# Four normalized attention blocks, multi-head then full-channel, over eight images

A Trainium2 kernel in raw Bass, and a series of changes to it. Each change is traced through the code, then its result is given.

The kernel runs eight images through two multi-head and two full-channel attention layers. A `Plan` builds one list, `plan.order`, and every engine walks it and issues only its own part of each item, so the engines meet through counted semaphores. For the head layers, scalar takes each `k` and `q` projection out of PSUM, gpsimd splits it into an upper and a lower part, and sync writes both parts to `k_scratch` and `q_scratch` and reads them back as rows of `k_stack` and `q_stack`. Each stack has two halves, used by alternate groups, whose filler rows are preset to ones or zeros. Score tiles give row maxima, which `shift` places in `qs`; pairs then give the shifted scores for the exponential and the value products.

## The inputs

The reference program's inputs, by name, type and shape:

~~~text
x: float32 [8, 32, 32, 128]
L0_conv_gn_scale: float32 [128]
L0_conv_gn_bias: float32 [128]
L0_conv_w_qkv: float32 [128, 384]
L0_conv_w_out: float32 [128, 128]
L0_conv_b_out: float32 [128]
L1_conv_t: float32 [8]
L1_conv_gn_scale: float32 [128]
L1_conv_gn_bias: float32 [128]
L1_conv_w_qkv: float32 [128, 384]
L1_conv_b_qkv: float32 [384]
L1_conv_w_out: float32 [128, 128]
L1_conv_b_out: float32 [128]
L2_conv_ln_g: float32 [128]
L2_conv_ln_b: float32 [128]
L2_conv_Wq: float32 [128, 128]
L2_conv_bq: float32 [128]
L2_conv_Wk: float32 [128, 128]
L2_conv_bk: float32 [128]
L2_conv_Wv: float32 [128, 128]
L2_conv_bv: float32 [128]
L2_conv_Wp: float32 [128, 128]
L2_conv_bp: float32 [128]
L3_conv_gamma: float32 [128]
L3_conv_beta: float32 [128]
L3_conv_wq: float32 [128, 128]
L3_conv_bq: float32 [128]
L3_conv_wk: float32 [128, 128]
L3_conv_bk: float32 [128]
L3_conv_wv: float32 [128, 128]
L3_conv_bv: float32 [128]
L3_conv_wp: float32 [128, 128]
L3_conv_bp: float32 [128]
~~~

## The kernel

This version passes the check below. Parts that the changes do not touch are left out, as marked.

~~~python
from contextlib import ExitStack
import numpy as np
import concourse.bass as bass
from concourse import mybir
P = 128
IMAGES, TOKENS, CHANNELS = 8, 1024, 128
HEADS, HD = 8, 16
GROUP = 4
KT = TOKENS // P
HALF = TOKENS // 2
QT = KT // 2
LAYERS_WITH_HEADS = 2
HEAD_STAGES = [(0, 0), (0, 1)] + [s for i in range(IMAGES - 2) for s in ((1, i), (0, i + 2))] + [(1, 6), (1, 7)]
FULL_STAGES = [(2, 0), (2, 1)] + [s for i in range(IMAGES - 2) for s in ((3, i), (2, i + 2))] + [(3, 6), (3, 7)]
FULLS_AFTER = {4: 1, 6: 2, 8: 2, 10: 2, 12: 2, 14: 2, 15: 5}
ROUNDS_OF_STAGE = 4
STAGE_SLOTS = KT * ROUNDS_OF_STAGE
ROUNDS = ROUNDS_OF_STAGE * len(HEAD_STAGES)
SLOTS = KT * ROUNDS
TILES = GROUP * KT
PROB_RING = 3
BANKS = 7
SINGLES = {"head": {"work": (0, 1, 2, 3, 4, 5, 6), "exp": (0, 1, 2, 3, 4, 5, 6)}, "full": {"work": (0, 1, 2, 3, 4, 5, 6)}}
DOUBLES = {"head": ((0, 1), (1, 2), (2, 3), (3, 4), (4, 5), (5, 6)), "full": ((0, 1), (1, 2), (2, 3), (3, 4), (4, 5), (5, 6))}
SUMS = 8
HEAD_SCALE = float(HD) ** -0.5
FULL_SCALE = float(CHANNELS) ** -0.5
GN_EPS, LN_EPS = 1e-5, 1e-3
Q_PART = [0, 0, 1]
K_PART = [0, 1, 0]
PARTS = 2
PARTS_RING = 3
STACK = HD * len(Q_PART)
SHIFT = 2
SHIFTS = 2 * SHIFT
ROWS = P // 2
HEAD_PAIRS = HEADS // 2
STACK_COLUMNS = 2 * HEAD_PAIRS * TOKENS
F32, F32R = mybir.dt.float32, mybir.dt.float32r
ALU = mybir.AluOpType
ACT = mybir.ActivationFunctionType
AX_X = mybir.AxisListType.X
GN_STEPS, LN_STEPS = 9, 8
NO_BANK = ("stats", "apply", "lnstats0", "lnstats1", "lnapply0", "lnapply1")
SMALL = ("gn1", "gn2")
TAKEN_BY_ACT = ("in", "up", "back", "v", "k", "q")
PROJECTIONS = ("k0", "k1", "q0", "q1", "v0", "v1")
SPLIT = ("k0", "k1", "q0", "q1")
HALVES = PROJECTIONS + ("out0", "out1")
COLUMNS = HALVES + SMALL
NORM = ("stats", "", "gn1", "", "gn2", "", "apply")
NORM_FAST = ("stats", "gn1", "gn2", "apply")
def half_of(name):
    return int(name[-1]) if name[-1] in "01" else 0
def kind_of(name):
    return name if name in ("gn1", "gn2") else name.rstrip("01")
class Banks:
    def __init__(self):
        self.holders, self.last, self.count = [None] * BANKS, [-1] * BANKS, 0
    def take(self, choices, holder):
        chosen = min(choices, key=lambda banks: max(self.last[b] for b in banks))
        before = []
        for b in chosen:
            if self.holders[b] is not None and self.holders[b] not in before:
                before.append(self.holders[b])
            self.holders[b], self.last[b] = holder, self.count
        self.count += 1
        return chosen, before
# ... lines 69 to 81 left out
def part_of(item, part):
    return "full" if item[0] in ("scores", "turn", "pv") else "head" if item[0] == "values" else part
class Plan:
    FIRST_TILES = 40
# ... lines 86 to 111 left out
    def in_pairs(self, item):
        return (item[0] in ("pair", "scores", "turn") or
                item[0] == "chunk" and item[1] not in NO_BANK + SMALL and item not in self.narrow)
    def in_work(self, item):
        return (item[0] in ("tile", "shift") or item[0] == "chunk" and item[1] not in NO_BANK and
                not self.in_pairs(item))
    def put(self, beat, *items):
        self.extra.setdefault(beat, []).extend(items)
    def h(self, g, slot):
        return self.head_beat[g, 0] + slot
    def f(self, k, t):
        return self.full_beat[KT * k] + t
    def chain(self, beat, layer, image, names):
        for n in names:
            for m in n.split("+") if n else ():
                self.put(beat, ("chunk", m, layer, image))
            beat += 1
        return beat
    def project(self, beat, layer, image, names):
        end = self.chain(beat, layer, image, names)
        if layer < LAYERS_WITH_HEADS:
            g = self.head_index[layer, image]
            at = {}
            for n in names:
                for m in n.split("+") if n else ():
                    at[m] = beat
                beat += 1
            for c, n in enumerate(SPLIT):
                self.put(at[n] + 1, ("write", g, c))
                for piece in {"k1": ("k0",), "q0": ("q0",), "q1": ("k1", "q1")}.get(n, ()):
                    self.put(at[n] + 4, ("read", g, piece))
            self.available[g] = at["q1"]
        return end
    def place_chunks(self):
        h, f, put = self.h, self.f, self.put
        one = list(PROJECTIONS)
        two = ["k0+k1+q0+q1", "v0+v1"]
        ln = ["up", "lnstats0", "lnstats1", "lnapply0", "lnapply1", "back"]
        ln_fast = ["up", "lnstats0+lnstats1", "lnapply0+lnapply1", "back"]
        last = IMAGES - 1
        for i in range(IMAGES):
            g0, g1 = self.head_index[0, i], self.head_index[1, i]
            k2, k3 = self.full_index[2, i], self.full_index[3, i]
            if i == 1:
                self.chain(h(0, 1), 0, i, ["q1"])
                put(h(0, 2), ("write", 1, SPLIT.index("q1")))
                put(h(0, 3), ("read", 1, "k0"), ("read", 1, "q0"))
                put(h(0, 5), ("read", 1, "k1"), ("read", 1, "q1"))
                self.available[1] = h(0, 1)
            if i >= 2:
                at = h(g0 - 2, {2: 24, 3: 23, 4: 18}.get(i, 14))
                put(at - (12 if i == 2 else 5), ("load", i))
                at = self.chain(at, 0, i, ["in", "stats", "", "gn1", "", "gn2", ""])
                self.chain(at + (1 if i == 4 else 0), 0, i, ["apply"])
                self.project(h(g0 - 1, 1), 0, i, one)
            self.chain(h(g0, 28), 0, i, ["out0"])
            self.chain(h(g0 + 1, 4), 0, i, ["out1"])
            late = i in (0, last)
            self.chain(h(g0 + 1, 5 if i == 0 else 7), 1, i, NORM_FAST if late else NORM)
            if late:
                self.project(h(g1 - 1, 9 if i == 0 else 11), 1, i, one)
            elif g1 - 2 in FULLS_AFTER:
                self.project(h(g1 - 1, 0) - KT * FULLS_AFTER[g1 - 2] + 3, 1, i, ["k0", "k1", "q0", "q1", "v0+v1"])
            else:
                self.project(h(g1 - 1, 1), 1, i, one)
            self.chain(h(g1, 28), 1, i, ["out0"])
            if i == 0:
# ... lines 179 to 245 left out
    STACK_SLOTS = 11
    FULL_BEAT_WEIGHT = 1.1
    DUE_BEFORE = 3
    def first(self):
        order = [("load", 0), ("constants",), ("load", 1), ("merge",)]
        order += [("chunk", n, 0, 0) for n in ("in", *NORM_FAST)]
        for n in ("k0", "k1", "q0", "v0", "v1", "q1"):
            order.append(("chunk", n, 0, 0))
            if n in SPLIT:
                order.append(("write", 0, SPLIT.index(n)))
            if n == "q0":
                order += [("read", 0, "k0"), ("read", 0, "q0")]
            elif n == "q1":
                order += [("read", 0, "q1"), ("read", 0, "k1")]
        order += [("chunk", n, 0, 1) for n in ("in", "stats")] + [("biases",)]
        order += [("chunk", n, 0, 1) for n in NORM_FAST[1:]]
        tiles = sum(self.tiles_of(-1), [])
        at = 8
        order += tiles[:at]
        for n in ("k0", "k1", "q0", "v0", "v1"):
            order.append(("chunk", n, 0, 1))
            order += tiles[at:at + 4]
            at += 4
            if n in SPLIT:
                order.append(("write", 1, SPLIT.index(n)))
        return order + tiles[at:]
    def tiles_of(self, b):
        groups = []
        for r, n in self.tiles.get(b, []):
            groups.append([("tile", r, n)])
            if n == 3 and r > 0 and ("shift", r - 1) not in self.shifted:
                groups[-1].append(("shift", r - 1))
                self.shifted.add(groups[-1][-1])
        for r, n in self.tiles.get(b - 1, [])[-1:]:
            if n == TILES - 1 and ("shift", r) not in self.shifted:
                groups[:1] = [(groups[0] if groups else []) + [("shift", r)]]
                self.shifted.add(("shift", r))
        return groups
    PATTERNS = {0: "PCPV", 1: "TPCPV", 2: "TPCTPV", 3: "TPCTTPV", 4: "TPCTTPTV"}
    SHIFT_LAST = True
    HALVES_PATTERN = "TPTPCUTTV"
    CHUNK_PATTERNS = {0: "PPVC", 1: "TPPVC", 2: "TPTPVC", 3: "TPTPTVC", 4: "TPTCUTPTV"}
# ... lines 288 to 291 left out
        def take(count):
            taken = sum(groups[:count], [])
            del groups[:count]
            return taken
# ... lines 296 to 367 left out
    def full_values(self, n):
        return [("pv", n // 2, QT * (n % 2) + k) for k in range(QT)]
    def follows_full(self, u):
        b = self.head_beat[u // STAGE_SLOTS, u % STAGE_SLOTS]
        return b > 0 and self.beats[b - 1][0] == "full"
# ... lines 373 to 463 left out
    def taker(self, item):
        return "act" if item[0] == "chunk" and kind_of(item[1]) in TAKEN_BY_ACT else "dve"
def attention_blocks(nc, x, weights, vectors, averages, out):
    plan = Plan()
    with ExitStack() as ctx:
        def sb(name, shape, dt=F32):
            return ctx.enter_context(nc.sbuf_tensor(name, shape, dt))
        def psum(name, shape, dt=F32):
            return ctx.enter_context(nc.psum_tensor(name, shape, dt))
        def sem(name):
            return ctx.enter_context(nc.semaphore(name))
# ... lines 475 to 524 left out
        def w_of(layer, n):
            return w[:, (3 * layer + n) * P:(3 * layer + n + 1) * P]
        def w_out(layer, g=0):
            n = 12 + (2 * layer + g if layer < 2 else 2 + layer)
            return w[:, n * P:(n + 1) * P]
        def vec_of(layer, n):
            return vec[:, 5 * layer + n:5 * layer + n + 1]
        banks = psum("banks", [P, BANKS, HALF])
        outs = psum("outs", [P, HALF])
        k_scratch = nc.dram_tensor("k_scratch", [PARTS, HD, HEADS, 2, HALF], F32, kind="Internal").ap()
        q_scratch = nc.dram_tensor("q_scratch", [PARTS, HD, 2, HEADS, HALF], F32, kind="Internal").ap()
        averages_loaded = sem("averages_loaded")
        vectors_loaded = sem("vectors_loaded")
        weights_loaded = sem("weights_loaded")
        weights_merged = sem("weights_merged")
        qbias_ready = sem("qbias_ready")
        ones_ready = [sem("ones0_ready"), sem("ones1_ready")]
        zeros_ready = [sem("zeros0_ready"), sem("zeros1_ready")]
        exponents_ready = sem("exponents_ready")
        columns_ready = sem("columns_ready")
        value_bias = sem("value_bias")
        weights_turned = sem("weights_turned")
        products_ready = sem("products_ready")
        products_kept = sem("products_kept")
        biases_ready = sem("biases_ready")
        image_loaded = [sem("image0_loaded"), sem("image1_loaded")]
        bank_full = sem("bank_full")
# ... lines 552 to 554 left out
        rstd_ready = sem("rstd_ready")
        h_ready = sem("h_ready")
        skip_ready = sem("skip_ready")
        upper_ready = sem("upper_ready")
# ... lines 559 to 583 left out
        def taken(*chunk):
            item = chunk if chunk[0] == "shift" else ("chunk", *chunk)
            return taken_by[plan.taker(item)], plan.takes[item] + 1
        def bank_of(item):
            first, last = plan.banks[item][0], plan.banks[item][-1]
            if first == last:
                return banks[:, first, :]
            return banks[:, first:last + 1, :].rearrange("p a k -> p (a k)")
        def halves_of(t):
            first = plan.rows_first["pair", t]
            return first, 1 - first
        def tiles_of(half):
            return slice(QT * half, QT * (half + 1))
        def columns_of(half):
            return slice(HALF * half, HALF * (half + 1))
        def stack_half(i):
            return slice(STACK_COLUMNS // 2 * i, STACK_COLUMNS // 2 * (i + 1))
        def heads_of(r):
            return GROUP // 2 * (r // 2 % 2), r % 2, r // ROUNDS_OF_STAGE % 2
        def h_of(layer, i):
            return h1[:, i % 2, :] if layer == 1 else h[:, :]
        def normed_of(layer, i):
            return tmp_columns if layer == 3 else x0[:, i % 2, :]
        def loaded_image(i):
            return y2[:, 1, :, :] if i == 1 else tmp[:, :, :]
        def image_at(tensor, i):
            return tensor[i].rearrange("(p j) c -> p j c", j=KT)
        def full_stage(n):
            return (n // KT, *FULL_STAGES[n // KT])
        def parts_of(name, layer, i):
            if layer < LAYERS_WITH_HEADS:
                both = parts[:, slot_of(name, layer, i), :, :]
            else:
                to = q_full if name[0] == "q" else k_full
                both = to[:, plan.full_index[layer, i] % 2, :, columns_of(half_of(name))]
            return both[:, 0, :], both[:, 1, :]
        def bias_of(name, layer):
            return qbias[:, layer:layer + 1] if name[0] == "q" else vec_of(layer, 3)
        def split_done(name, layer, i):
            return lower_ready, plan.split[name, layer, i] + 1
        def y_done(layer, i, pairs_of_tiles):
            return f_y, QT * plan.full_index[layer, i] + pairs_of_tiles
        def tmp_free(use):
            before = plan.tmp_before[use]
            if before is None:
                return None
            if before[0] == "load":
                return taken("in", 0, before[1])
            if before[0] == "ln":
                return taken("back", 2, before[1])
            return h_ready, plan.gn[3, before[1]] + 1
        def slot_of(name, layer, i):
            return plan.split[name, layer, i] % PARTS_RING
        def raw_of(name, layer, i):
            return parts[:, slot_of(name, layer, i), 1, :].bitcast(F32)
        def slot_free(name, layer, i):
            before = plan.slot_before[name, layer, i]
            if before is None:
                return None
            if before[1] < LAYERS_WITH_HEADS:
                return parts_out[slot_of(name, layer, i)], 16 * PARTS * plan.parts_sent[before]
            return split_done(*before)
        with nc.Block() as block:
            @block.sync
            def _(sp):
                def load(i):
                    if i >= 2:
                        sp.wait_ge(*tmp_free(("load", i)))
                    sp.dma_start(loaded_image(i), image_at(x, i)).then_inc(image_loaded[i % 2], 16)
                def write(g, c):
                    n, half, at = SPLIT[c][0], half_of(SPLIT[c]), slot_of(SPLIT[c], *HEAD_STAGES[g])
                    sp.wait_ge(*split_done(SPLIT[c], *HEAD_STAGES[g]))
                    if g > 0:
                        sp.wait_ge(stacked[n + "0"], 64 * g)
                        sp.wait_ge(stacked[n + "1"], 64 * g)
                    for part in range(PARTS):
                        to = k_scratch[part, :, :, half, :] if n == "k" else q_scratch[part, :, half, :, :]
                        to = to.rearrange("r h t -> h r t")
                        sp.dma_start(to, parts[:, at, part, :].bitcast(F32)).then_inc(parts_out[at], 16)
                def read(g, piece):
                    n, at = piece[0], half_of(piece)
                    first = 0 if n == "k" else 2
                    if g < 2:
                        sp.wait_ge((ones_ready if n == "k" else zeros_ready)[g], 2)
                    if g >= 2:
                        sp.wait_ge(pair_full, 4 * STAGE_SLOTS * (g - 1))
                    for c in range(first, first + 2):
                        if n == "k" or c % 2 == at:
                            part = (SPLIT[c], *HEAD_STAGES[g])
                            sp.wait_ge(parts_out[slot_of(*part)], 16 * PARTS * plan.parts_sent[part])
                    some = slice(HEAD_PAIRS // 2 * at, HEAD_PAIRS // 2 * (at + 1))
                    both, again = (0, PARTS * HD) if n == "k" else (HD, 0)
                    for half in range(2):
                        for first, count in ((both, PARTS * HD), (again, HD)):
                            part = slice(ROWS * half + first, ROWS * half + first + count)
                            if n == "k":
                                rows = ks[part, g % 2, :, some, :].rearrange("r a m t -> r m (a t)")
                                heads = k_scratch.rearrange("b r (m h) a t -> h (b r) m (a t)", h=2)
                                heads = heads[half, 0:count, some, :]
                            else:
                                rows = qs[part, g % 2, at, :, :]
                                heads = q_scratch.rearrange("b r a (m h) t -> h a (b r) m t", h=2)[half, at, 0:count]
                            sp.dma_start(rows.bitcast(F32), heads).then_inc(stacked[piece], 16)
                def shift(r):
                    first, a, i = heads_of(r)
                    sp.wait_ge(*taken("shift", r))
                    for half in range(2):
                        for j in range(SHIFT):
                            at = ROWS * (half + 1) - SHIFT + j
                            row = qs[at:at + 1, i, a, first:first + GROUP // 2, :]
                            part = shift_parts[TILES // 4 * half:TILES // 4 * (half + 1), j, :]
                            sp.dma_start(row.rearrange("o h (n q) -> o (h n) q", n=QT).bitcast(F32),
                                         part.bitcast(F32)).then_inc(shift_in[r % 2], 16)
                def store(m):
                    k, layer, i = full_stage(2 * m)
                    final = k + 1 == len(FULL_STAGES)
                    if layer != 3 or m % 2 == 0 and not final:
                        return
                    tiles = slice(2 * (m % QT) - (0 if final else 2), 2 * (m % QT) + 2)
                    sp.wait_ge(f_y, m + 1)
                    sp.dma_start(image_at(out, i)[:, tiles, :], y2[:, i % 2, tiles, :]
                                 ).then_inc(y_stored[i % 2], 16)
                for item in plan.order:
# ... lines 707 to 709 left out
                    elif kind == "constants":
                        sp.dma_start(avg[:, :], averages).then_inc(averages_loaded, 16)
                        sp.dma_start(vec[:, :], vectors).then_inc(vectors_loaded, 16)
                        sp.dma_start(w[:, :], weights).then_inc(weights_loaded, 16)
                    elif kind == "merge":
                        sp.wait_ge(weights_loaded, 16)
                        columns = slice(12 * P, 16 * P)
                        for n in range(GROUP):
                            rows = slice(2 * HD * n, 2 * HD * n + HD)
                            to = w[2 * HD * n + HD:2 * HD * (n + 1), columns].rearrange("r (l g c) -> r l g c", l=2, g=2)
                            both = weights[rows, columns].rearrange("r (l g c) -> r l g c", l=2, g=2)
                            sp.dma_start(to[:, :, 0, :], both[:, :, 1, :]).then_inc(weights_merged, 16)
                    elif kind == "write":
                        write(*item[1:])
# ... lines 724 to 727 left out
                    elif kind == "y":
                        store(item[1])
                sp.wait_ge(y_stored[0], 16 * 2 * IMAGES // 2)
                sp.wait_ge(y_stored[1], 16 * (2 * (IMAGES // 2 - 1) + QT))
            @block.gpsimd
            def _(pool):
                def inverse_root(layer, i):
                    n = KT if layer == 2 else 1
                    if layer == 2:
                        pool.wait_ge(ln_step, LN_STEPS * plan.ln[layer, i] + 6)
                    else:
                        pool.wait_ge(*taken("gn2", layer, i))
                    nc.gpsimd.tensor_tensor(rstd[:, 0:n], var_eps[:, 0:n], minus_half[:, 0:n],
                                            ALU.pow).then_inc(rstd_ready, 1)
                def deviation(layer, i):
                    step0 = GN_STEPS * plan.gn[layer, i]
                    pool.wait_ge(*taken("gn1", layer, i))
                    nc.gpsimd.tensor_tensor(dev[:, :], mv[:, 0, 0:1], gmean[:, :], ALU.subtract
                                            ).then_inc(gn_step, 1)
                    pool.wait_ge(gn_step, step0 + 4)
                    nc.gpsimd.tensor_tensor(dev[:, :], dev[:, :], dev[:, :], ALU.mult).then_inc(gn_step, 1)
                    pool.wait_ge(gn_step, step0 + 5)
                    nc.gpsimd.tensor_tensor(var_in[:, :], dev[:, :], mv[:, 0, 1:2], ALU.add).then_inc(gn_step, 1)
                def scale_and_shift(layer, i):
                    step0 = GN_STEPS * plan.gn[layer, i]
                    pool.wait_ge(rstd_ready, plan.roots[layer, i] + 1)
                    if plan.gn[layer, i] > 0:
                        pool.wait_ge(h_ready, plan.gn[layer, i])
                    nc.gpsimd.tensor_tensor(gscale[:, :], rstd[:, 0:1], vec_of(layer, 0), ALU.mult
                                            ).then_inc(gn_step, 1)
                    pool.wait_ge(gn_step, step0 + 7)
                    nc.gpsimd.tensor_tensor(gshift[:, 0:1], gmean[:, :], gscale[:, :], ALU.mult
                                            ).then_inc(gn_step, 1)
                    pool.wait_ge(gn_step, step0 + 8)
                    nc.gpsimd.tensor_tensor(gshift[:, 1:2], vec_of(layer, 1), gshift[:, 0:1], ALU.subtract
                                            ).then_inc(gn_step, 1)
                def apply(layer, i):
                    pool.wait_ge(gn_step, GN_STEPS * (plan.gn[layer, i] + 1))
                    nc.gpsimd.tensor_scalar(h_of(layer, i), normed_of(layer, i), gscale[:, :], gshift[:, 1:2],
                                            ALU.mult, ALU.add).then_inc(h_ready, 1)
                def scale_outputs(r):
                    g, half = r // 2 % 2, r % 2
                    pool.wait_ge(o_inverse, r + 1)
                    if r >= ROUNDS_OF_STAGE:
                        pool.wait_ge(o_ready, 2 * (r // ROUNDS_OF_STAGE - 1) + half + 1)
                    inv = o_inv[:, :].unsqueeze(2).to_broadcast([P, HALF // 32, HD])
                    nc.gpsimd.tensor_tensor(o_both[:, half, :, HD * g:HD * (g + 1)], o_turn[:, :, 0:HD], inv,
                                            ALU.mult).then_inc(o_scaled, 1)
                def add_bias(layer, i):
                    if layer == 2:
                        pool.wait_ge(ln_step, LN_STEPS * (plan.ln[layer, i] + 1))
                        to = x2tok[:, :, :]
                    else:
                        pool.wait_ge(*taken("up", 3, i))
                        to = y2[:, i % 2, :, :]
                    if plan.full_index[layer, i] == 0:
                        pool.wait_ge(biases_ready, 1)
                    bias = obias_row[:, layer - 2, :].unsqueeze(1).to_broadcast([P, KT, CHANNELS])
                    nc.gpsimd.tensor_tensor(to, to, bias, ALU.add).then_inc(skip_ready, 1)
                def split(name, layer, i):
                    n = plan.split[name, layer, i]
                    upper, lower = parts_of(name, layer, i)
                    pool.wait_ge(*taken(name, layer, i))
                    nc.gpsimd.tensor_copy(upper, raw_of(name, layer, i)).then_inc(upper_ready, 1)
                    pool.wait_ge(upper_ready, n + 1)
                    nc.gpsimd.tensor_tensor(lower, raw_of(name, layer, i), upper.bitcast(F32), ALU.subtract
                                            ).then_inc(lower_ready, 1)
                def fill_ones(i):
                    for rows in (slice(ROWS // 2, ROWS), slice(ROWS + ROWS // 2, P)):
                        nc.gpsimd.memset(k_stack[rows, stack_half(i)].bitcast(F32), 1.0).then_inc(ones_ready[i], 1)
                fill_ones(0)
                pool.wait_ge(ones_ready[0], 2)
                for item in plan.order:
                    kind = item[0]
                    if kind == "outputs":
                        scale_outputs(item[1])
                    if kind != "chunk":
                        continue
                    name, layer, i = item[1:]
                    if name == "gn1":
                        deviation(layer, i)
                    elif name in ("gn2", "lnstats1"):
                        inverse_root(layer, i)
                        if name == "gn2":
                            scale_and_shift(layer, i)
                    elif name == "apply":
                        apply(layer, i)
                    elif name in SPLIT:
                        split(name, layer, i)
                        if (name, layer, i) == ("q0", 0, 1):
                            pool.wait_ge(*split_done(name, layer, i))
                            fill_ones(1)
                            pool.wait_ge(ones_ready[1], 2)
                    elif name == "lnapply1" or name == "up" and layer == 3:
                        add_bias(layer, i)
            @block.scalar
            def _(act):
                def chunk(item):
                    _, name, layer, i = item
                    kind, half = kind_of(name), half_of(name)
                    if kind not in TAKEN_BY_ACT:
                        return
# ... lines 830 to 859 left out
                def shift(r):
                    act.wait_ge(bank_full, plan.use["shift", r] + 1)
                    if r > 0:
                        act.wait_ge(shift_in[(r - 1) % 2], 16 * SHIFTS * ((r + 1) // 2))
                    nc.scalar.copy(shift_parts[:, 0, :], bank_of(("shift", r))[0:TILES // 2, 0:P]
                                   ).then_inc(shift_hi, 1)
# ... lines 866 to 885 left out
                def full_exp(n):
                    act.wait_ge(f_max, n + 1)
                    probs_free(("f_exp", n))
                    nc.scalar.activation(p_full[:, n % 2, :], bank_of(("scores", n)), ACT.Exp,
                                         bias=neg_max1[:, n % SUMS:n % SUMS + 1],
                                         accum_out=sum1[:, n % SUMS:n % SUMS + 1]).then_inc(f_exp, 1)
                def full_copy(n):
                    act.wait_ge(f_turned, n + 1)
                    m = n // 2
                    if n % 2 == 0:
                        probs_free(("turn", m))
                    nc.scalar.copy(pT_full[m % 2][:, :, P * (n % 2):P * (n % 2 + 1)],
                                   bank_of(("turn", n)).rearrange("p (k q) -> p k q", q=P)).then_inc(f_copied, 1)
# ... lines 899 to 913 left out
            def _(dve):
                def chunk(item):
# ... lines 916 to 921 left out
                    if kind == "stats":
# ... lines 923 to 925 left out
                        for t in range(2):
                            nc.vector.bn_stats(stats[:, t, :], normed_of(layer, i)[:, columns_of(t)]
                                               ).then_inc(gn_step, 1)
                        dve.wait_ge(gn_step, step0 + 2)
                        nc.vector.bn_aggr(mv[:, 0, :], stats[:, 0:2, :]).then_inc(gn_step, 1)
                    elif kind == "gn1":
                        dve.wait_ge(bank_full, plan.use[item] + 1)
                        nc.vector.tensor_copy(gmean[:, :], bank_of(item)[:, 0:1]).then_inc(taken_by["dve"], 1)
                    elif kind == "gn2":
                        dve.wait_ge(bank_full, plan.use[item] + 1)
                        nc.vector.tensor_scalar(var_eps[:, 0:1], bank_of(item)[:, 0:1], GN_EPS, None, ALU.add
                                                ).then_inc(taken_by["dve"], 1)
                        if (layer, i) == (0, 0):
                            fill_zeros(0, ROWS)
                            fill_zeros(1, 0)
                            fill_zeros(1, ROWS)
                    elif kind == "lnstats":
                        if half == 0:
                            dve.wait_ge(*taken("up", layer, i))
                            dve.wait_ge(gn_step, GN_STEPS * (plan.norms_before[layer, i] - 1) + 6)
                        for j in range(QT * half, QT * (half + 1)):
                            last = nc.vector.bn_stats(stats[:, j, :], x2tok[:, j, :])
                        last.then_inc(ln_step, 1)
                        dve.wait_ge(ln_step, ln_step0 + 3 * half + 1)
                        for j in range(QT * half, QT * (half + 1)):
                            last = nc.vector.bn_aggr(mv[:, j, :], stats[:, j, :])
                        last.then_inc(ln_step, 1)
                        dve.wait_ge(ln_step, ln_step0 + 3 * half + 2)
                        nc.vector.tensor_scalar(var_eps[:, tiles_of(half)], mv[:, tiles_of(half), 1],
                                                LN_EPS, None, ALU.add).then_inc(ln_step, 1)
                    elif kind == "lnapply":
                        if half == 0:
# ... lines 958 to 960 left out
                        for j in range(QT * half, QT * (half + 1)):
                            last = nc.vector.tensor_scalar(tmp[:, j, :], x2tok[:, j, :], mv[:, j, 0:1],
                                                           rstd[:, j:j + 1], ALU.subtract, ALU.mult)
                        last.then_inc(ln_step, 1)
                    elif kind == "out":
                        x_of = x0 if layer == 0 else h1
                        dve.wait_ge(bank_full, plan.use[item] + 1)
                        if (layer, i, half) == (0, 0, 0):
                            dve.wait_ge(biases_ready, 1)
                        nc.vector.scalar_tensor_tensor(x_of[:, i % 2, columns_of(half)], bank_of(item),
                                                       obias[:, layer:layer + 1], x_of[:, i % 2, columns_of(half)],
                                                       ALU.add, ALU.add).then_inc(taken_by["dve"], 1)
                def fill_zeros(i, row):
                    rows = slice(row + ROWS // 2, row + ROWS)
                    nc.vector.memset(q_stack[rows, stack_half(i)].bitcast(F32), 0.0).then_inc(zeros_ready[i], 1)
                def shift(r):
                    dve.wait_ge(shift_hi, r + 1)
                    nc.vector.tensor_tensor(shift_parts[:, 1, :], bank_of(("shift", r))[0:TILES // 2, 0:P],
                                            shift_parts[:, 0, :].bitcast(F32), ALU.subtract
                                            ).then_inc(taken_by["dve"], 1)
                def tile_maximum(r, n):
                    t = plan.tile_nth["tile", r, n]
                    dve.wait_ge(tile_full, t + 1)
                    column = TILES // 2 * (n % 2) + n // 2
# ... lines 985 to 991 left out
                def turn_outputs(r):
                    dve.wait_ge(pv_done, KT * (r + 1))
                    if r > 0:
                        dve.wait_ge(o_scaled, r)
                    nc.vector.transpose(o_turn[:, :, :].rearrange("p b c -> p (b c)"), outs[:, :]
                                        ).then_inc(o_turned, 1)
                    dve.wait_ge(o_turned, r + 1)
                    nc.vector.reciprocal(o_inv[:, :], o_turn[:, :, HD]).then_inc(o_inverse, 1)
# ... lines 1000 to 1010 left out
                def full_max(n):
                    dve.wait_ge(f_scores, n + 1)
                    nc.vector.tensor_reduce(neg_max1[:, n % SUMS:n % SUMS + 1],
                                            bank_of(("scores", n)), AX_X, ALU.max, negate=True).then_inc(f_max, 1)
                def full_inverse(n):
                    dve.wait_ge(f_exp, n + 1)
                    nc.vector.reciprocal(inv1[:, n % SUMS:n % SUMS + 1], sum1[:, n % SUMS:n % SUMS + 1]
                                         ).then_inc(f_inv, 1)
                def full_output(m):
# ... lines 1020 to 1026 left out
                    for j in range(2):
                        n = 2 * m + j
                        t = n % KT
                        skip = x2tok[:, t, :] if layer == 2 else y2[:, i % 2, t, :]
                        last = nc.vector.scalar_tensor_tensor(
                            y2[:, i % 2, t, :], outs[:, P * j:P * (j + 1)],
                            inv1[:, n % SUMS:n % SUMS + 1], skip, ALU.mult, ALU.add)
                    last.then_inc(f_y, 1)
                nc.vector.memset(minus_half[:, :], -0.5).then_inc(exponents_ready, 1)
                fill_zeros(0, 0)
                dve.wait_ge(vectors_loaded, 16)
                for layer in range(4):
                    scale = 1.0 if layer < LAYERS_WITH_HEADS else FULL_SCALE
                    nc.vector.tensor_scalar(qbias[:, layer:layer + 1], vec_of(layer, 2), scale, None, ALU.mult
                                            ).then_inc(qbias_ready, 1)
                for item in plan.order:
                    kind = item[0]
                    if kind == "chunk":
                        chunk(item)
                    elif kind == "biases":
# ... lines 1047 to 1049 left out
                        for layer in (2, 3):
                            nc.vector.tensor_scalar(w_of(layer, 0), w_of(layer, 0), FULL_SCALE, None, ALU.mult
                                                    ).then_inc(scaled_ready, 1)
                        for n, column in enumerate((22, 23, 14, 19)):
# ... lines 1054 to 1081 left out
            def _(pe):
# ... lines 1083 to 1096 left out
                def turn(bank, blocks, source):
                    for n, j in enumerate(blocks):
                        last = nc.tensor.transpose(bank[:, P * n:P * (n + 1)], source(j), ident)
                    return last
                def product(item, to, weights, moving):
                    if item not in plan.by_columns:
                        return nc.tensor.matmul(to, weights, moving, start=True, stop=True)
                    for n in range(P // 32):
                        some = slice(32 * n, 32 * (n + 1))
                        last = nc.tensor.matmul(to[some, :], weights[:, some], moving, start=True, stop=True)
                    return last
                def chunk(item):
# ... lines 1109 to 1132 left out
                    elif kind in ("q", "k", "v"):
                        if layer == 2:
                            pe.wait_ge(*taken("back", 2, i))
                        else:
                            pe.wait_ge(h_ready, plan.gn[layer, i] + 1)
                        if (layer, i) == (0, 0):
                            pe.wait_ge(weights_loaded, 16)
# ... lines 1140 to 1156 left out
                def shift(r):
                    wait_for_banks(("shift", r))
                    pe.wait_ge(max_ready, r + 1)
                    to = bank_of(("shift", r))[0:TILES // 2, 0:P]
                    if ("shift", r) in plan.by_columns:
                        last = nc.tensor.matmul(to, neg_max[:, r % 2, :], ident, start=True, stop=True)
                    else:
                        last = nc.tensor.transpose(to, neg_max[:, r % 2, :], ident)
                    last.then_inc(bank_full, 1)
                def score_tile(r, n):
                    first, a, i = heads_of(r)
                    heads, t, keys, half = first + n // (2 * KT), n // 4 % QT, n // 2 % 2, n % 2
                    rows = slice(ROWS * half, ROWS * (half + 1) - SHIFT)
                    if n == 0:
                        for piece in (("k0", "q0"), ("q1",), ("k1",), ())[r % ROUNDS_OF_STAGE]:
                            pe.wait_ge(stacked[piece], 64 * (r // ROUNDS_OF_STAGE + 1))
                    wait_for_banks(("tile", r, n))
                    nc.tensor.matmul(bank_of(("tile", r, n)), qs[rows, i, a, heads, P * t:P * (t + 1)],
                                     ks[rows, i, keys, heads, :], start=True, stop=True).then_inc(tile_full, 1)
                def pair(t):
                    u, n = t // 2, t % 2
# ... lines 1178 to 1181 left out
                    for k, half in enumerate(halves_of(t)):
                        rows = slice(ROWS * half, ROWS * (half + 1))
                        wait_for_banks(("pair", t), k)
                        nc.tensor.matmul(banks[:, plan.banks["pair", t][k], :],
                                         ks[rows, i, key // QT, first + n, P * (key % QT):P * (key % QT + 1)],
                                         qs[rows, i, a, first + n, :], start=True, stop=True).then_inc(pair_full, 1)
                def wait_for_outs(before):
                    if before is None:
                        return
                    if before[0] == "outputs":
                        pe.wait_ge(o_turned, before[1] + 1)
                    else:
                        pe.wait_ge(f_y, before[1] + 1)
# ... lines 1195 to 1213 left out
                def full_scores(n):
                    k, layer, i = full_stage(n)
                    if n % KT == 0:
                        pe.wait_ge(*split_done("k1", layer, i))
                        pe.wait_ge(*split_done("q1", layer, i))
                    wait_for_banks(("scores", n))
                    queries = slice(P * (n % KT), P * (n % KT + 1))
# ... lines 1221 to 1227 left out
                def full_turn(n):
                    pe.wait_ge(f_exp, n + 1)
                    wait_for_banks(("turn", n))
                    turn(bank_of(("turn", n)), range(KT), lambda j: p_full[:, n % 2, P * j:P * (j + 1)]
                         ).then_inc(f_turned, 1)
                def full_values(m, step):
                    at, layer, i = full_stage(2 * m)
                    j = step // QT
                    if step == 0:
                        pe.wait_ge(*taken("v1", layer, i))
                        wait_for_outs(plan.outs_before["pv", m])
                    if step % QT == 0:
# ... lines 1240 to 1284 left out
def kernel(**inputs):
# ... lines 1286 to 1290 left out
    C = CHANNELS
    def by_kind(w):
        return w.reshape(w.shape[0], HEADS, 3, HD).transpose(0, 2, 1, 3).reshape(w.shape[0], 3 * C)
    def padded(w):
        n = w.shape[1]
        rows = np.zeros((HEADS, 2 * HD, n), w.dtype)
        rows[:, :HD] = w.reshape(HEADS, HD, n)
        return rows.reshape(2, P, n).transpose(1, 0, 2).reshape(P, 2 * n)
# ... lines 1299 to 1321 left out
    args = [nc.dram_tensor(n, v.shape, _mybir.dt.from_np(v.dtype), kind="ExternalInput").ap()
            for n, v in arrays.items()]
    out = nc.dram_tensor("out", (IMAGES, TOKENS, C), _mybir.dt.float32, kind="ExternalOutput").ap()
# ... lines 1325 to 1328 left out
~~~

## The check

Each version is built for the chip and then run in the instruction-level simulator with its race detector on. The run must end, and the outputs must be finite and agree with the reference within bounds. A version can fail by a data race (a PSUM bank conflict among them), a semaphore race, a deadlock, NaN or inf, wrong values, a read of memory that it has not written, or a refusal by the build. The simulator fills memory that was never written with NaN and refuses most reads of bytes that still belong to an earlier tile.

## Change 1, to the kernel above

~~~diff
--- before.py
+++ after.py
@@ -155,8 +155,7 @@
             if i == 1:
                 self.chain(h(0, 1), 0, i, ["q1"])
                 put(h(0, 2), ("write", 1, SPLIT.index("q1")))
-                put(h(0, 3), ("read", 1, "k0"), ("read", 1, "q0"))
-                put(h(0, 5), ("read", 1, "k1"), ("read", 1, "q1"))
+                put(h(0, 5), ("read", 1, "q1"))
                 self.available[1] = h(0, 1)
             if i >= 2:
                 at = h(g0 - 2, {2: 24, 3: 23, 4: 18}.get(i, 14))
@@ -268,6 +267,7 @@
             at += 4
             if n in SPLIT:
                 order.append(("write", 1, SPLIT.index(n)))
+        order += [("read", 1, n) for n in ("k0", "q0", "k1")]
         return order + tiles[at:]
     def tiles_of(self, b):
         groups = []
@@ -814,7 +814,7 @@
                         apply(layer, i)
                     elif name in SPLIT:
                         split(name, layer, i)
-                        if (name, layer, i) == ("q0", 0, 1):
+                        if (name, layer, i) == ("q1", 0, 0):
                             pool.wait_ge(*split_done(name, layer, i))
                             fill_ones(1)
                             pool.wait_ge(ones_ready[1], 2)
~~~

The change moves the group 1 reads of `k0`, `q0` and `k1` from beats to the end of `first()`'s image 1 projections, and calls `fill_ones(1)` after the `q1` split of image 0. Two things are to be checked: whether `fill_ones(1)` completes before `read(1, ...)` writes the same rows of `k_stack`, and whether each early read waits for every `write` into `k_scratch` or `q_scratch` it depends on.

`fill_ones(1)` issues two gpsimd memsets, over partitions 32–63 and 96–127 of the second half of `k_stack`, each raising `ones_ready[1]` by 1. The group 1 reads of `k0` and `k1` wait for `(ones_ready if n == "k" else zeros_ready)[g]` at 2, so neither DMA starts before both memsets have completed. On gpsimd the fill follows the `q1` split of image 0, which needs nothing from group 1, so that wait is always met.

The image 1 loop appends the writes of `k0`, `k1` and `q0`; the three reads stand behind them on sync. For `k`, `read` waits on `parts_out` for both `k0` and `k1`; for `q0`, the test `c % 2 == at` leaves `q0` alone. Each write adds 2 × 16 = 32, the unit of `16 * PARTS * plan.parts_sent[part]`. Each write first waits for 64 on both `stacked` counts of its letter, four DMAs of 16 per group 0 read, so the scratch is free. `q1` fills the other `half` of `q_scratch`, which only its own later read takes. Every early read finds its data landed.

Verdict: it passes the check.

Result: the version passed the check.

## Change 2, on top of change 1

~~~diff
--- before.py
+++ after.py
@@ -153,10 +153,7 @@
             g0, g1 = self.head_index[0, i], self.head_index[1, i]
             k2, k3 = self.full_index[2, i], self.full_index[3, i]
             if i == 1:
-                self.chain(h(0, 1), 0, i, ["q1"])
-                put(h(0, 2), ("write", 1, SPLIT.index("q1")))
-                put(h(0, 5), ("read", 1, "q1"))
-                self.available[1] = h(0, 1)
+                self.project(h(0, 1), 0, i, one)
             if i >= 2:
                 at = h(g0 - 2, {2: 24, 3: 23, 4: 18}.get(i, 14))
                 put(at - (12 if i == 2 else 5), ("load", i))
~~~

The change replaces the separate `q1` chunk, write and read for image 1 in `place_chunks` with a `project` call over all of `PROJECTIONS`, leaving `first()` as it is. Two things are to be checked: whether each image 1 projection in `plan.order` agrees with the counts in `plan.split`, `plan.takes` and `plan.use`, and whether `stacked` reaches each awaited multiple of 64 only when that group's rows have landed.

`first()` already lists `k0`, `k1`, `q0`, `v0` and `v1` of image 1, and `project` lists them again from `h(0, 1)`. `plan.split`, `plan.takes` and `plan.use` have one entry per name, layer and image, so the later occurrence's number replaces the earlier one's. Gpsimd's splits run four for image 0, three from `first()`, then `k0` again as the eighth, so `split_done("k0", 0, 1)` is 8.

On sync, `write(1, 0)` in `first()` waits for that 8 in `lower_ready` with four splits made. Gpsimd's fifth split, the first `k0`, waits for scalar's take of the later `k0`. Scalar needs `bank_full` at the later `k0`'s number. On tensor that product lies behind round 0 pairs, which read the `qs` rows sync's `shift(0)` fills, and `shift(0)` stands behind `write(1, 0)`. The circle is closed.

The reads of `k0`, `q0` and `k1` also occur twice, at 64 each, so `stacked["k0"]` would hold 192, group 2's value, without group 2's rows. Sync stops before any group 1 read, so the deadlock is met first.

Verdict: it deadlocks.

Result: the version deadlocked.

~~~text
DeadlockException: Deadlock detected!
simulate(): machine quiescent with 29 timeline(s) still parked — deadlock:
  core 0 I-102: parked on SemWait { wait: SyncWait { sync_type: semaphore, id: 127, ant_name: Some("lower_ready"), wait_mode: sem_ge_imm, wait_value: Some(8), wait_reg: None }, receive_overhead_ns: 0 }
  core 0 I-1254: parked on SemWait { wait: SyncWait { sync_type: semaphore, id: 119, ant_name: Some("taken_by_act"), wait_mode: sem_ge_imm, wait_value: Some(14), wait_reg: None }, receive_overhead_ns: 35 }
  core 0 I-1256: parked on DeviceAcquire { device: Engine { engine: Pool, component: WAIT_STAGE }, role: OTHER, parts: DeviceParts { mask: 65535, mode: 0 } }
  core 0 I-1258: parked on DeviceAcquire { device: Engine { engine: Pool, component: WAIT_STAGE }, role: OTHER, parts: DeviceParts { mask: 65535, mode: 0 } }
[cut]
~~~

## Change 3, to the kernel above

~~~diff
--- before.py
+++ after.py
@@ -153,11 +153,7 @@
             g0, g1 = self.head_index[0, i], self.head_index[1, i]
             k2, k3 = self.full_index[2, i], self.full_index[3, i]
             if i == 1:
-                self.chain(h(0, 1), 0, i, ["q1"])
-                put(h(0, 2), ("write", 1, SPLIT.index("q1")))
-                put(h(0, 3), ("read", 1, "k0"), ("read", 1, "q0"))
-                put(h(0, 5), ("read", 1, "k1"), ("read", 1, "q1"))
-                self.available[1] = h(0, 1)
+                self.project(h(0, 1), 0, i, one)
             if i >= 2:
                 at = h(g0 - 2, {2: 24, 3: 23, 4: 18}.get(i, 14))
                 put(at - (12 if i == 2 else 5), ("load", i))
~~~

The change replaces the `q1` chunk, write and four reads for image 1 in `place_chunks` with a `project` call over all of `PROJECTIONS`, leaving `first()` as it is. Two things are to be checked: whether each image 1 projection and write in `plan.order` matches the semaphore counts planned for it, and whether `fill_ones(1)` never overwrites rows of `k_stack` that `read(1, ...)` has filled.

`PROJECTIONS` names `k0`, `k1`, `q0`, `q1`, `v0` and `v1`; five of these for image 1, with the writes of `k0`, `k1` and `q0`, already stand in `first()`. Counts are looked up by name, layer and image, so both occurrences share one entry, and it holds the later number. Splits 0–3 belong to image 0 and 4–6 to `first()`'s image 1 chunks, so the repeated `k0` is split 7. The first `("write", 1, 0)` thus awaits `lower_ready` at 8.

Only gpsimd raises `lower_ready`. After four splits it stands at the first image 1 `k0`, waiting on `taken` for the repeated one. Scalar in turn needs `bank_full` at the repeated product's number. That product follows round 0 pairs on tensor; they read `qs` rows that sync sends in `shift(0)`, behind the blocked write. Nothing in this ring can move.

The test `(name, layer, i) == ("q0", 0, 1)` matches twice, so `fill_ones(1)` would run twice. `read(1, "k0")` waits only for 2, which leaves the second fill unordered against its rows. Gpsimd stops at `k0`, ahead of either fill, so this fault is never reached.

Verdict: it deadlocks.

Result: the version deadlocked.

~~~text
DeadlockException: Deadlock detected!
simulate(): machine quiescent with 25 timeline(s) still parked — deadlock:
  core 0 I-102: parked on SemWait { wait: SyncWait { sync_type: semaphore, id: 127, ant_name: Some("lower_ready"), wait_mode: sem_ge_imm, wait_value: Some(8), wait_reg: None }, receive_overhead_ns: 0 }
  core 0 I-1230: parked on SemWait { wait: SyncWait { sync_type: semaphore, id: 119, ant_name: Some("taken_by_act"), wait_mode: sem_ge_imm, wait_value: Some(14), wait_reg: None }, receive_overhead_ns: 35 }
  core 0 I-1232: parked on DeviceAcquire { device: Engine { engine: Pool, component: WAIT_STAGE }, role: OTHER, parts: DeviceParts { mask: 65535, mode: 0 } }
  core 0 I-1234: parked on DeviceAcquire { device: Engine { engine: Pool, component: WAIT_STAGE }, role: OTHER, parts: DeviceParts { mask: 65535, mode: 0 } }
[cut]
~~~

## Change 4, to the kernel above

~~~diff
--- before.py
+++ after.py
@@ -153,11 +153,7 @@
             g0, g1 = self.head_index[0, i], self.head_index[1, i]
             k2, k3 = self.full_index[2, i], self.full_index[3, i]
             if i == 1:
-                self.chain(h(0, 1), 0, i, ["q1"])
-                put(h(0, 2), ("write", 1, SPLIT.index("q1")))
-                put(h(0, 3), ("read", 1, "k0"), ("read", 1, "q0"))
-                put(h(0, 5), ("read", 1, "k1"), ("read", 1, "q1"))
-                self.available[1] = h(0, 1)
+                self.project(h(0, 1), 0, i, one)
             if i >= 2:
                 at = h(g0 - 2, {2: 24, 3: 23, 4: 18}.get(i, 14))
                 put(at - (12 if i == 2 else 5), ("load", i))
@@ -259,16 +255,7 @@
                 order += [("read", 0, "q1"), ("read", 0, "k1")]
         order += [("chunk", n, 0, 1) for n in ("in", "stats")] + [("biases",)]
         order += [("chunk", n, 0, 1) for n in NORM_FAST[1:]]
-        tiles = sum(self.tiles_of(-1), [])
-        at = 8
-        order += tiles[:at]
-        for n in ("k0", "k1", "q0", "v0", "v1"):
-            order.append(("chunk", n, 0, 1))
-            order += tiles[at:at + 4]
-            at += 4
-            if n in SPLIT:
-                order.append(("write", 1, SPLIT.index(n)))
-        return order + tiles[at:]
+        return order + sum(self.tiles_of(-1), [])
     def tiles_of(self, b):
         groups = []
         for r, n in self.tiles.get(b, []):
~~~

The change takes image 1's layer 0 projections and writes out of `first()` and schedules all six, with their writes and reads, through `project` from `h(0, 1)`. Two things are to be checked: whether every group 1 `score_tile` comes after the chunks its `stacked` waits depend on, and whether `fill_ones(1)`, run after the `q0` split, finishes before `read(1, "k0")` writes `k_stack`.

`PROJECTIONS` names six chunks, so `project` puts `k0` to `v1` on beats `h(0, 1)` to `h(0, 6)`. Writes follow one beat after each of the four in `SPLIT`; the reads fall at `h(0, 6)` for `k0`, `h(0, 7)` for `q0` and `h(0, 8)` for `k1` and `q1`. Rounds 0–3 hold 4 × 32 = 128 tiles. `FIRST_TILES` is 40, the other 88 fill beats, and `STACK_SLOTS` holds round 4 back 11 beats past `available[1]`, the beat of `q1`. Round 4 starts behind all four reads. Its wait of 128 is two reads of 64, and `write(1, c)` has waited for group 0's 64, so the groups cannot mix.

Each chunk now occurs once, so the `q0` test in gpsimd's loop calls `fill_ones(1)` once, after the split at `h(0, 3)`. Its two memsets raise `ones_ready[1]` to 2 on completion, and `read(1, "k0")` waits for 2 before sending rows 32–47 and 96–111. The `q0` split depends on its take by scalar and on no group 1 read, so gpsimd reaches the fill and the read follows it.

Verdict: it passes the check.

Result: the version passed the check.

## Change 5, on top of change 4

~~~diff
--- before.py
+++ after.py
@@ -1,3 +1,4 @@
+from collections import deque
 from contextlib import ExitStack
 import numpy as np
 import concourse.bass as bass
@@ -525,8 +526,8 @@
         weights_loaded = sem("weights_loaded")
         weights_merged = sem("weights_merged")
         qbias_ready = sem("qbias_ready")
-        ones_ready = [sem("ones0_ready"), sem("ones1_ready")]
-        zeros_ready = [sem("zeros0_ready"), sem("zeros1_ready")]
+        ones_ready = sem("ones_ready")
+        zeros_ready = sem("zeros_ready")
         exponents_ready = sem("exponents_ready")
         columns_ready = sem("columns_ready")
         value_bias = sem("value_bias")
@@ -583,8 +584,6 @@
             return slice(QT * half, QT * (half + 1))
         def columns_of(half):
             return slice(HALF * half, HALF * (half + 1))
-        def stack_half(i):
-            return slice(STACK_COLUMNS // 2 * i, STACK_COLUMNS // 2 * (i + 1))
         def heads_of(r):
             return GROUP // 2 * (r // 2 % 2), r % 2, r // ROUNDS_OF_STAGE % 2
         def h_of(layer, i):
@@ -650,8 +649,8 @@
                 def read(g, piece):
                     n, at = piece[0], half_of(piece)
                     first = 0 if n == "k" else 2
-                    if g < 2:
-                        sp.wait_ge((ones_ready if n == "k" else zeros_ready)[g], 2)
+                    if g == 0:
+                        sp.wait_ge(*((ones_ready, 2) if n == "k" else (zeros_ready, 3)))
                     if g >= 2:
                         sp.wait_ge(pair_full, 4 * STAGE_SLOTS * (g - 1))
                     for c in range(first, first + 2):
@@ -779,11 +778,8 @@
                     pool.wait_ge(upper_ready, n + 1)
                     nc.gpsimd.tensor_tensor(lower, raw_of(name, layer, i), upper.bitcast(F32), ALU.subtract
                                             ).then_inc(lower_ready, 1)
-                def fill_ones(i):
-                    for rows in (slice(ROWS // 2, ROWS), slice(ROWS + ROWS // 2, P)):
-                        nc.gpsimd.memset(k_stack[rows, stack_half(i)].bitcast(F32), 1.0).then_inc(ones_ready[i], 1)
-                fill_ones(0)
-                pool.wait_ge(ones_ready[0], 2)
+                nc.gpsimd.memset(k_stack[ROWS // 2:ROWS, :].bitcast(F32), 1.0).then_inc(ones_ready, 1)
+                pool.wait_ge(ones_ready, 1)
                 for item in plan.order:
                     kind = item[0]
                     if kind == "outputs":
@@ -801,10 +797,6 @@
                         apply(layer, i)
                     elif name in SPLIT:
                         split(name, layer, i)
-                        if (name, layer, i) == ("q0", 0, 1):
-                            pool.wait_ge(*split_done(name, layer, i))
-                            fill_ones(1)
-                            pool.wait_ge(ones_ready[1], 2)
                     elif name == "lnapply1" or name == "up" and layer == 3:
                         add_bias(layer, i)
             @block.scalar
@@ -923,9 +915,7 @@
                         nc.vector.tensor_scalar(var_eps[:, 0:1], bank_of(item)[:, 0:1], GN_EPS, None, ALU.add
                                                 ).then_inc(taken_by["dve"], 1)
                         if (layer, i) == (0, 0):
-                            fill_zeros(0, ROWS)
-                            fill_zeros(1, 0)
-                            fill_zeros(1, ROWS)
+                            fill_stacks()
                     elif kind == "lnstats":
                         if half == 0:
                             dve.wait_ge(*taken("up", layer, i))
@@ -957,9 +947,11 @@
                         nc.vector.scalar_tensor_tensor(x_of[:, i % 2, columns_of(half)], bank_of(item),
                                                        obias[:, layer:layer + 1], x_of[:, i % 2, columns_of(half)],
                                                        ALU.add, ALU.add).then_inc(taken_by["dve"], 1)
-                def fill_zeros(i, row):
-                    rows = slice(row + ROWS // 2, row + ROWS)
-                    nc.vector.memset(q_stack[rows, stack_half(i)].bitcast(F32), 0.0).then_inc(zeros_ready[i], 1)
+                def fill_stacks():
+                    nc.vector.memset(q_stack[ROWS // 2:ROWS, STACK_COLUMNS // 2:].bitcast(F32), 0.0
+                                     ).then_inc(zeros_ready, 1)
+                    nc.vector.memset(k_stack[ROWS + ROWS // 2:P, :].bitcast(F32), 1.0).then_inc(ones_ready, 1)
+                    nc.vector.memset(q_stack[ROWS + ROWS // 2:P, :].bitcast(F32), 0.0).then_inc(zeros_ready, 1)
                 def shift(r):
                     dve.wait_ge(shift_hi, r + 1)
                     nc.vector.tensor_tensor(shift_parts[:, 1, :], bank_of(("shift", r))[0:TILES // 2, 0:P],
@@ -1020,7 +1012,8 @@
                             inv1[:, n % SUMS:n % SUMS + 1], skip, ALU.mult, ALU.add)
                     last.then_inc(f_y, 1)
                 nc.vector.memset(minus_half[:, :], -0.5).then_inc(exponents_ready, 1)
-                fill_zeros(0, 0)
+                nc.vector.memset(q_stack[ROWS // 2:ROWS, 0:STACK_COLUMNS // 2].bitcast(F32), 0.0
+                                 ).then_inc(zeros_ready, 1)
                 dve.wait_ge(vectors_loaded, 16)
                 for layer in range(4):
                     scale = 1.0 if layer < LAYERS_WITH_HEADS else FULL_SCALE
~~~

The change merges the per-half `ones_ready` and `zeros_ready` semaphores into one each, divides the stack fills between gpsimd and `fill_stacks` on vector, and imports `deque`. Two things are to be checked: whether `ones_ready` at 2 and `zeros_ready` at 3 imply that all fills of `k_stack` and `q_stack` are complete, and whether group 1 reads stay ordered after those fills when only `g == 0` waits.

`ones_ready` has two increments: gpsimd's memset of `k_stack[ROWS // 2:ROWS, :]` and the `k_stack[ROWS + ROWS // 2:P, :]` memset in `fill_stacks`. `zeros_ready` has three, all on vector: the opening memset of `q_stack` rows 32–63, first half, then the second half of those rows and rows 96–127 across both halves. The waits are 2 and 3, the full totals, so neither can pass with a fill outstanding. Together the five memsets cover both row bands and both halves of each stack. `fill_stacks` runs in the `gn2` chunk of image 0, ahead of every group 0 read in `plan.order`.

Sync reaches `read(0, "k0")` and `read(0, "q0")` inside `first()`, and there the `g == 0` waits hold for `ones_ready` at 2 and `zeros_ready` at 3. Sync's sequencer executes its waits before dispatching what follows, as the Trainium skill's DMA page puts semaphore waits on the issuing sequencer. The group 1 reads begin at `h(0, 6)`, later in that stream, so every fill of their half has completed before they are issued. `deque` is used nowhere.

Verdict: it passes the check.

Result: the version passed the check.
